# A change to a kernel

A Trainium2 kernel in raw Bass. Each change is traced through the code before it is run; then its result is given, and at the end why.

## The inputs

From the reference program:

~~~python
kernel_name = 'mk_adaln_d1_jaxref_r8_570c22'
~~~

The reference program's inputs, by name, type and shape:

~~~text
L0_attn_x: float32 [8, 512, 128]
L0_attn_Wq: float32 [128, 128]
L0_attn_Wkv: float32 [256, 128]
L0_attn_Wo: float32 [128, 128]
L0_ffn_Wqkv: float32 [6, 128, 3072]
L0_ffn_q_scale: float32 [6, 64]
L0_ffn_k_scale: float32 [6, 64]
L0_ffn_Wo: float32 [6, 1024, 128]
L0_ffn_ln_g: float32 [6, 128]
L0_ffn_ln_b: float32 [6, 128]
L0_ffn_W1: float32 [6, 128, 682]
L0_ffn_b1: float32 [6, 682]
L0_ffn_W2: float32 [6, 341, 128]
L0_ffn_b2: float32 [6, 128]
L0_c: float32 [8, 128]
L0_wmod: float32 [128, 768]
~~~

## The kernel

This version passes the check below. Parts that the changes do not touch are left out, as marked.

~~~python
from contextlib import ExitStack
import numpy as np
import concourse.bass as bass
from concourse import mybir
ALU = mybir.AluOpType
ACT = mybir.ActivationFunctionType
AX = mybir.AxisListType
F32 = mybir.dt.float32
F32R = mybir.dt.float32r
P = 128
BATCH, N, DIM = 8, 512, 128
TILES = N // P
XW = N + 1
DEPTH, HEADS, DH, WIN = 6, 16, 64, 32
INNER = HEADS * DH
IC = INNER // P
# ... lines 17 to 32 left out
C_DEN = C_ROT + TILES * 2 * 2 * DH
# ... lines 34 to 37 left out
C_ONE = C_THREE + 2 * HEADS
# ... lines 39 to 46 left out
def shape_constants():
# ... lines 48 to 57 left out
    half = np.arange(0, DH, 2, dtype=np.float32)
    inv_freq = (np.float32(1.0) / np.float32(10000.0) ** (half / np.float32(DH))).astype(np.float32)
    pos = np.arange(N, dtype=np.float32)
    freqs = (pos[:, None] * inv_freq[None, :]).astype(np.float64)
    base = ((half + np.float32(0.4 * DH)) / np.float32(1.4 * DH)).astype(np.float64)
    scale = base[None, :] ** ((pos.astype(np.float64)[:, None] - N // 2) / (WIN // 2))
    cos, sin = (np.concatenate([f(freqs)] * 2, -1) for f in (np.cos, np.sin))
    sin[:, :DH // 2] *= -1.0
    scale = np.concatenate([scale, scale], -1)
    tables = 0.5 * np.stack([np.concatenate([f * scale * 8.0, f / scale], -1) for f in (cos, sin)], 1)
    c[:, C_ROT:C_DEN] = tables.reshape(TILES, P, 2 * 2 * DH).transpose(1, 0, 2).reshape(P, -1)
# ... lines 69 to 80 left out
def constant_views(consts):
    width = 2 * 2 * DH
    return {
# ... lines 84 to 87 left out
        "rot_base": [[consts[:, C_ROT + t * width + i * 2 * DH:C_ROT + t * width + (i + 1) * 2 * DH] for i in range(2)]
# ... lines 89 to 99 left out
def local_stack(nc, w, LAYERS, const_sb, xT, x_done, w_split, tables):
# ... lines 101 to 103 left out
    def alive(u, d):
        return not isinstance(u, int) or 0 <= u + d < NU
# ... lines 106 to 120 left out
    LOW, HIGH = slice(0, DH), slice(DH, P)
# ... lines 122 to 132 left out
    def cols_of(a):
        return slice(a * INNER, (a + 1) * INNER)
    def heads_of(a):
        return slice(a * HEADS, (a + 1) * HEADS)
    with ExitStack() as ctx:
        def sb(name, shape, dtype=F32):
            return ctx.enter_context(nc.sbuf_tensor("st_" + name, shape, dtype))
        def sem(name):
            return ctx.enter_context(nc.semaphore("st_" + name))
        wqkv = sb("wqkv", [P, 3, 2, INNER], F32R)
        wo = sb("wo", [P, IC, P])
        w1 = sb("w1", [P, 2 * HID])
        w2 = sb("w2", [P, HC, P])
        ln_g = sb("ln_g", [P, LAYERS])
        ln_b = sb("ln_b", [P, LAYERS])
        b1 = sb("b1", [P, LAYERS, 2 * HC])
        b2 = sb("b2", [P, LAYERS])
# ... lines 150 to 156 stand in the diff
        v_tok = sb("v_tok", [P, 2, INNER])
        v_bd = sb("v_bd", [P, 2, WPT, 2, INNER // 2])
        qT = sb("qT", [P, 2, INNER])
        k_bd = sb("k_bd", [P, IC, 2, WIN + N])
        s = sb("s", [P, 2, INNER])
        mx = sb("mx", [P, 2, HEADS])
        den = sb("den", [P, 2, 2, HEADS])
        probT = sb("probT", [P, INNER])
        o = sb("o", [P, INNER])
        oT = sb("oT", [P, INNER])
# ... lines 167 to 171 left out
        ps = ctx.enter_context(nc.psum_tensor("st_ps", [P, NBANKS * BANK], F32))
# ... lines 173 to 178 left out
        KINDS = ("q", "k", "z", "v", "tq", "tk", "pt", "sim", "o", "m1", "m2", "h", "y", "ot")
        PER_UNIT = {k: {"m1": 1, "m2": 1, "h": HC, "y": 1}.get(k, TILES) for k in KINDS}
        ready = {k: sem(k + "_ready") for k in KINDS}
        qk_ready = [ready["q"], ready["k"]]
        taken = {k: sem(k + "_taken") for k in KINDS if k not in ("q", "k")}
        squared, rot_read, rot_done, normed = (
            [sem(f"{k}_{a}") for a in "qk"] for k in ("squared", "rot_read", "rot_done", "normed"))
        ss_sum, ss_ready, rn_ready, rn_final = (sem(k) for k in ("ss_sum", "ss_ready", "rn_ready", "rn_final"))
        xs_high, xs_ready = sem("xs_high"), sem("xs_ready")
        max_ready, shifted, exp_ready, den_ready = sem("max_ready"), sem("shifted"), sem("exp_ready"), sem("den_ready")
        ff_squared, ff_rstd, ff_xn = sem("ff_squared"), sem("ff_rstd"), sem("ff_xn")
        gelu_ready = sem("gelu_ready")
        ff_gain, ff_newton, pool_own = sem("ff_gain"), sem("ff_newton"), sem("pool_own")
        def jobs_of(t):
# ... lines 193 to 203 stand in the diff
        FIRST_BANK = {job: banks[0] for job, banks in zip(JOBS, BANKS)}
        def slot_of(kind, d, index):
            first = FIRST_BANK[(kind, d, index)] * BANK
            return ps[:, first:min(first + INNER, NBANKS * BANK)]
        def slot_free(eng, u, at):
            held, back = set(BANKS[at]), at
            while held:
                back -= 1
                over, i = divmod(back, len(JOBS))
# ... lines 213 to 219 left out
                if kind in ("q", "k"):
                    eng.wait_ge(squared[kind == "k"], count)
# ... lines 222 to 233 left out
        with nc.Block() as block:
            @block.sync
            def _(sp):
                for dst, src in ((ln_g, "ln_g"), (ln_b, "ln_b"), (b1[:, :, :].rearrange("p l c -> p (l c)"), "b1"), (b2, "b2")):
                    sp.dma_start(dst[:, :], w[src]).then_inc(small_in, 16)
                def load_wqkv(layer, kind):
                    a = "qkv".index(kind)
                    src = w_split[layer * 3 + a, :, :] if isinstance(layer, int) \
                        else w_split[bass.ds(layer * 3 + a, 1), :, :].rearrange("l p n -> p (l n)")
                    sp.dma_start(wqkv[:, a, :, :].bitcast(F32).rearrange("p a n -> p (a n)"), src)\
# ... lines 244 to 246 left out
                def load_wo(layer):
                    src = one("wo", layer)
                    src = src.rearrange("(c p) n -> p c n", p=P) if isinstance(layer, int) else src.rearrange("l (c p) n -> p (l c) n", p=P)
                    sp.dma_start(wo[:, :, :], src).then_inc(wo_in, 16)
# ... lines 251 to 258 left out
                def load_table(layer, t):
                    src = tables[layer, :, t, :] if isinstance(layer, int) \
                        else tables[bass.ds(layer, 1), :, t, :].rearrange("l p n -> p (l n)")
                    sp.dma_start(rot[:, t, :, :].rearrange("p a d -> p (a d)"), src).then_inc(rot_in[t], 16)
                def spread_v(u, t):
                    par = t % 2
                    sp.wait_ge(taken["v"], tiles_done(u, 0, t))
                    sp.wait_ge(ready["o"], tiles_done(u, 0, t))
                    for a in range(2) if t else ():
                        cols = slice(a * INNER // 2, (a + 1) * INNER // 2)
                        sp.dma_start(v_bd[a * 2 * WIN:a * 2 * WIN + WIN, par, 0, a, :],
                                     v_tok[P - WIN:P, 1 - par, cols]).then_inc(carry_in[par], 16)
                    for a in range(2):
                        rows = slice(a * 2 * WIN, (a + 1) * 2 * WIN)
                        cols = slice(a * INNER // 2, (a + 1) * INNER // 2)
                        for g in range(1, WPT):
                            sp.dma_start(v_bd[rows, par, g, a, :], v_tok[(g - 1) * WIN:(g + 1) * WIN, par, cols])\
                              .then_inc(vbd_in[par], 16)
                        sp.dma_start(v_bd[a * 2 * WIN + WIN:(a + 1) * 2 * WIN, par, 0, a, :], v_tok[0:WIN, par, cols])\
                          .then_inc(vbd_in[par], 16)
                def unit(u, layer=None, what=None):
                    for t in range(TILES):
# ... lines 281 to 288 left out
                        if what == "wqkv" and t == TILES - 1:
                            for kind in "qk":
# ... lines 291 to 317 left out
            def _(pe):
                pe.wait_ge(zeroed, 2)
                pe.sem_inc(ready["o"], 2)
                def unit(u):
                    for t in range(TILES):
                        at = STARTS[t]
                        for i, ((kind, d, index), _) in enumerate(jobs_of(t)):
# ... lines 325 to 327 left out
                            out = slot_of(kind, d, index)
                            par = index % 2
                            if kind in ("q", "k", "v"):
# ... lines 331 to 334 left out
                                for c in range(2):
                                    for n, (x_part, w_part) in enumerate(PASSES):
                                        rhs = wqkv[:, "qkv".index(kind), w_part, :]
                                        if kind == "v":
                                            rhs = rhs.rearrange("p (h a d) -> p a h d", a=2, d=DH)[:, c, :, :]
                                        else:
                                            rhs = rhs[:, c * 512:(c + 1) * 512]
                                        last = pe.matmul(out[:, c * 512:(c + 1) * 512],
                                                         xs[:, x_part, t * P:(t + 1) * P], rhs,
                                                         start=(n == 0), stop=(n == len(PASSES) - 1))
                            elif kind == "z":
                                pe.wait_ge(taken["ot"], tiles_done(u, d, index))
                                pe.wait_ge(wo_in, layer_of(u, d) * 16 + 16)
                                for c in range(IC):
                                    last = pe.matmul(out[:, 0:P], wo[:, c, :], oT[:, c * P:(c + 1) * P],
# ... lines 350 to 356 stand in the diff
                                pe.wait_ge(exp_ready, tiles_done(u, d, index))
                                for c in range(IC):
                                    last = pe.transpose(out[:, c * P:(c + 1) * P], s[:, par, c * P:(c + 1) * P], ident)
                            elif kind == "sim":
                                pe.wait_ge(taken["tk"], tiles_done(u, d, index))
                                pe.wait_ge(taken["tq"], tiles_done(u, d, index))
                                for c in range(IC):
                                    for g in range(WPT):
                                        key = index * P + g * WIN
                                        last = pe.matmul(
                                            out[g * WIN:(g + 1) * WIN, c * P:(c + 1) * P],
                                            qT[:, par, c * P + g * WIN:c * P + (g + 1) * WIN],
                                            k_bd[:, c, :, key:key + 2 * WIN], start=True, stop=True)
                            elif kind == "o":
                                pe.wait_ge(taken["pt"], tiles_done(u, d, index))
                                pe.wait_ge(vbd_in[par], spread_count(u, d, index))
                                if index:
                                    pe.wait_ge(carry_in[par], carry_count(u, d, index))
                                for c in range(IC):
                                    for g in range(WPT):
                                        last = pe.matmul(
                                            out[g * WIN:(g + 1) * WIN, c * P:(c + 1) * P],
                                            probT[:, c * P + g * WIN:c * P + (g + 1) * WIN],
                                            v_bd[:, par, g, :, c * DH:(c + 1) * DH], start=True, stop=True)
                            elif kind == "ot":
# ... lines 382 to 384 left out
                            elif kind == "m1":
# ... lines 386 to 388 left out
                            elif kind == "m2":
# ... lines 390 to 409 left out
            def _(act):
# ... lines 411 to 413 left out
                def round_half(u, d, half):
# ... lines 415 to 418 left out
                    cols = slice(half * 2 * P, (half + 1) * 2 * P)
                    act.activation(xs[:, 0, cols], columns_of(batch_of(u, d), half * 2 * P, 2 * P), ACT.Copy)\
# ... lines 421 to 423 left out
                def unit(u):
                    for t in range(TILES):
                        n = tiles_done(u, 0, t)
                        start = isinstance(u, int)
                        def square(a):
                            act.wait_ge(qk_ready[a], n)
                            if not (start and n < 2):
                                act.wait_ge(rot_done[a], n - 1)
                            act.activation(qk_sq[:, cols_of(a)], slot_of("qk"[a], 0, t), ACT.Square).then_inc(squared[a], 1)
                        def reciprocal_norm():
                            act.wait_ge(ss_ready, n)
                            if not (start and n < 3):
                                act.wait_ge(normed[1], n - 2)
                            r = rn[:, t % 2, :]
                            act.activation(r, ss[:, t % 2, :], ACT.Ln, scale=SS_SCALE).then_inc(rn_ready, 1)
                            act.wait_ge(rn_ready, 2 * n - 1)
                            act.activation(r, r, ACT.Exp, bias=rn_shift, scale=-0.5).then_inc(rn_ready, 1)
                        d1, t1 = divmod(t - 1, TILES)
                        d2, t2 = divmod(t - 2, TILES)
# ... lines 443 to 445 left out
                        if alive(u, d1):
                            act.wait_ge(ready["tq"], n - 1)
                            if not (start and n < 4):
                                act.wait_ge(ready["sim"], n - 3)
                            act.activation(qT[:, t1 % 2, :], slot_of("tq", d1, t1), ACT.Copy).then_inc(taken["tq"], 1)
                        if alive(u, 0):
                            square(1)
                        if alive(u, d1):
                            act.wait_ge(ready["tk"], n - 1)
                            src = slot_of("tk", d1, t1).rearrange("p (c n) -> p c n", n=P)
                            for a in range(2):
# ... lines 457 to 465 stand in the diff
                            if t1 and not (start and n < 2):
                                act.wait_ge(carry_in[t1 % 2], carry_count(u, d1, t1))
# ... lines 468 to 473 stand in the diff
                            round_half(u, 0, 1)
                        if alive(u, d3):
                            act.wait_ge(ready["ot"], n - 3)
# ... lines 477 to 489 stand in the diff
                                act.wait_ge(ready["m2"], units_done(u, -2))
                            act.activation(xc2[:, :], xc[:, :], ACT.Square).then_inc(ff_squared, 1)
                        if t == 0 and alive(u, -2):
                            act.wait_ge(taken["m2"], units_done(u, -2))
                            if alive(u, -3):
                                act.wait_ge(ff_xn, units_done(u, -3))
                            act.activation(rstd[:, :], var[:, :], ACT.Ln).then_inc(ff_rstd, 1)
                            act.wait_ge(ff_rstd, units_done(u, -2, 2, 0))
                            act.activation(rstd[:, :], rstd[:, :], ACT.Exp, scale=-0.5).then_inc(ff_rstd, 1)
                        if t == 1 and alive(u, -2):
                            for j in range(HC):
# ... lines 501 to 504 left out
                                gate = slot_of("h", -2, j)[0:rows, 512:512 + N]
# ... lines 506 to 510 left out
            def _(dve):
# ... lines 512 to 516 left out
                def remainder_half(u, d, half):
                    dve.wait_ge(xs_high, halves_done(u, d, half))
                    cols = slice(half * 2 * P, (half + 1) * 2 * P)
                    dve.tensor_tensor(xs[:, 1, cols], columns_of(batch_of(u, d), half * 2 * P, 2 * P),
                                      xs[:, 0, cols].bitcast(F32), ALU.subtract).then_inc(xs_ready, 1)
                remainder_half(0, 0, 0)
                remainder_half(0, 0, 1)
                def unit(u):
                    start = isinstance(u, int)
                    for t in range(TILES):
                        n = tiles_done(u, 0, t)
                        d2, t2 = divmod(t - 2, TILES)
                        if t == 1 and alive(u, -2):
                            dve.wait_ge(ff_rstd, units_done(u, -2, 2, 1))
                            dve.scalar_tensor_tensor(xc[:, :], xc[:, :], column(ln_g, P, layer_of(u, -2)), rstd[:, :],
# ... lines 532 to 550 stand in the diff
                                   .then_inc(ss_ready, 1)
                            src = slot_of("qk"[a], 0, t).rearrange("p (h g d) -> p h g d", h=HEADS, g=2)
                            dst = qk_sq[:, cols].rearrange("p (h g d) -> p h g d", h=HEADS, g=2)
                            for g in range(2):
                                sines = rot[:, t, 1, a * DH + g * (DH // 2):a * DH + (g + 1) * (DH // 2)]
                                last = dve.tensor_tensor(dst[:, :, g, :], src[:, :, 1 - g, :],
                                                         sines.unsqueeze(1).to_broadcast([P, HEADS, DH // 2]), ALU.mult)
                            last.then_inc(rot_read[a], 1)
                        if alive(u, 0):
                            rotate(0)
# ... lines 561 to 565 left out
                        d1, t1 = divmod(t - 1, TILES)
                        if alive(u, d1):
                            par = t1 % 2
                            dve.wait_ge(ready["sim"], n - 1)
                            if not (start and n < 4):
                                dve.wait_ge(ready["pt"], n - 3)
                            scores = s[:, par, :].rearrange("p (h k) -> p h k", h=HEADS)
                            dve.tensor_tensor(scores, slot_of("sim", d1, t1).rearrange("p (h k) -> p h k", h=HEADS),
                                              mask[0 if t1 == 0 else 1].unsqueeze(1).to_broadcast([P, HEADS, 2 * WIN]),
# ... lines 575 to 580 stand in the diff
                                dve.wait_ge(ready["h"], units_done(u, -2, HC, HC - 1))
                            dve.tensor_tensor(xc[:, :], columns_of(batch_of(u, -1), 0, N), slot_of("m1", -1, 0)[:, 0:N],
                                              ALU.subtract).then_inc(taken["m1"], 1)
                        if t == 0 and alive(u, -2):
                            dve.wait_ge(ready["m2"], units_done(u, -2))
                            dve.tensor_scalar(var[:, :], slot_of("m2", -2, 0)[:, 0:N], LN_EPS, None,
                                              ALU.add).then_inc(taken["m2"], 1)
                        if t == 2 and alive(u, -2):
                            dve.wait_ge(ready["y"], units_done(u, -2))
                            for rows, first in ((LOW, 0), (HIGH, 1)):
                                x = columns_of(batch_of(u, -2), first, N, rows)
                                last = dve.scalar_tensor_tensor(x, slot_of("y", -2, 0)[rows, 0:N],
                                                                column(b2, rows, layer_of(u, -2)), x, ALU.add, ALU.add)
                            last.then_inc(taken["y"], 1)
                            dve.wait_ge(taken["y"], units_done(u, -2))
                            dve.sem_inc(x_done, 1)
                        if t == 1 and alive(u, -2):
                            dve.wait_ge(ff_newton, units_done(u, -2, 4, 3))
                            dve.tensor_scalar(xc[:, :], xc[:, :], 0.5, column(ln_b, P, layer_of(u, -2)), ALU.mult,
                                              ALU.add).then_inc(ff_xn, 1)
                        d3, t3 = divmod(t - 3, TILES)
                        if alive(u, d3):
                            dve.wait_ge(ready["z"], n - 3)
                            for rows, first in ((LOW, 0), (HIGH, 1)):
                                x = columns_of(batch_of(u, d3), t3 * P + first, P, rows)
# ... lines 606 to 617 stand in the diff
                                dve.wait_ge(ready["ot"], n - 3)
                            dve.tensor_tensor(
                                o[:, :].rearrange("p (h d) -> p h d", h=HEADS),
                                slot_of("o", d2, t2).rearrange("p (h d) -> p h d", h=HEADS),
                                den[:, t2 % 2, 1, :].unsqueeze(2).to_broadcast([P, HEADS, DH]),
                                ALU.mult).then_inc(taken["o"], 1)
                        if t == 1 and alive(u, -2):
                            for j in range(HC):
                                rows = min(P, HID - j * P)
                                dve.wait_ge(gelu_ready, units_done(u, -2, HC, j))
                                dve.scalar_tensor_tensor(hid[0:rows, j, :], slot_of("h", -2, j)[0:rows, 0:N],
                                                         column(b1, rows, layer_of(u, -2), j), hid[0:rows, j, :],
                                                         ALU.add, ALU.mult).then_inc(taken["h"], 1)
                loop(dve, unit, ST_FILL.get('dve', 0))
            @block.gpsimd
            def _(pool):
                pool.wait_ge(small_in, 64)
                def unit(u):
                    start = isinstance(u, int)
                    for t in range(TILES):
                        n = tiles_done(u, 0, t)
                        par = t % 2
# ... lines 640 to 646 stand in the diff
                            chain = 3 * n - 3
                            pool.tensor_tensor(w_, r, r, ALU.mult).then_inc(pool_own, 1)
                            pool.wait_ge(pool_own, chain + 1)
                            pool.tensor_tensor(w_, w_, q, ALU.mult).then_inc(pool_own, 1)
                            pool.wait_ge(pool_own, chain + 2)
                            pool.tensor_tensor(w_, three[:, :], w_, ALU.subtract).then_inc(pool_own, 1)
# ... lines 653 to 659 stand in the diff
                                               ALU.mult).then_inc(normed[a], 1)
                        if t == 1 and alive(u, -2):
                            chain = units_done(u, -2, 4, 0)
                            pool.wait_ge(ff_rstd, units_done(u, -2, 2, 1))
                            pool.tensor_tensor(xc2[:, :], rstd[:, :], rstd[:, :], ALU.mult).then_inc(ff_newton, 1)
                            pool.wait_ge(ff_newton, chain)
                            pool.tensor_tensor(xc2[:, :], xc2[:, :], var[:, :], ALU.mult).then_inc(ff_newton, 1)
                            pool.wait_ge(ff_newton, chain + 1)
                            pool.tensor_tensor(xc2[:, :], three[:, 0:1].to_broadcast([P, N]), xc2[:, :], ALU.subtract)\
# ... lines 669 to 671 left out
                            pool.tensor_tensor(xc[:, :], xc[:, :], xc2[:, :], ALU.mult).then_inc(ff_newton, 1)
# ... lines 673 to 679 left out
                        if alive(u, d):
                            pool.wait_ge(max_ready, n - 1)
                            scores = s[:, tt % 2, :].rearrange("p (h k) -> p h k", h=HEADS)
                            pool.tensor_tensor(scores, scores, mx[:, tt % 2, :].unsqueeze(2).to_broadcast([P, HEADS, 2 * WIN]),
                                               ALU.subtract).then_inc(shifted, 1)
# ... lines 685 to 698 left out
def modulated_attention(nc, w, const_sb, mod, xT, x_done, x1_dram, w_split, tables):
# ... lines 700 to 704 left out
    def alive(b, d):
        return not isinstance(b, int) or 0 <= b + d < BATCH
# ... lines 707 to 710 left out
    with ExitStack() as ctx:
        def sb(name, shape, dtype=F32):
            return ctx.enter_context(nc.sbuf_tensor("at_" + name, shape, dtype))
        def sem(name):
            return ctx.enter_context(nc.semaphore("at_" + name))
        def bank(name, n=1):
# ... lines 717 to 741 left out
        qk_scale = sb("qk_scale", [P, 2, DEPTH, 2 * DH])
        rot = sb("rot", [P, TILES, 2, 2 * DH])
        w_raw = sb("w_raw", [P, INNER])
        w_parts = sb("w_parts", [P, 2, INNER], F32R)
        ps_s = [bank(f"s{i}") for i in range(UNITS)]
        ps_t = bank("t", UNITS)
        ps_m = [bank("m0"), bank("m1")]
# ... lines 749 to 756 left out
        squared, root, newton, gained, normed = (
            [sem(f"{k}_{i}") for i in range(2)] for k in ("squared", "root", "newton", "gained", "normed"))
# ... lines 759 to 761 left out
        t_ready, exp_ready, rden_own = (sem(k) for k in ("t_ready", "exp_ready", "rden_own"))
        M_JOBS = [(0, 0, "den", -1, 1), (0, 1, "mt", -1, 3), (1, 0, "q", 0, 1), (1, 1, "rd", -1, 1), (2, 0, "k", 0, 1),
                  (3, 0, "round", -1, 2), (3, 1, "x", 1, 0), (4, 0, "den", -1, 2), (4, 1, "mt", 0, 0),
                  (5, 0, "q", 0, 2), (5, 1, "rd", -1, 2), (6, 0, "k", 0, 2), (6, 1, "mean0", 1, 0),
                  (7, 0, "round", -1, 3), (8, 0, "den", -1, 3), (8, 1, "mt", 0, 1), (9, 0, "rd", -1, 3),
                  (9, 0, "q", 0, 3), (9, 1, "v", 0, 0), (10, 0, "var0", 1, 0), (10, 0, "k", 0, 3),
                  (10, 1, "wo", -1, 0), (11, 0, "round", 0, 0), (11, 1, "mean1", -1, 0), (12, 0, "den", 0, 0),
                  (12, 1, "mt", 0, 2), (12, 1, "var1", -1, 0), (13, 0, "q", 1, 0), (13, 1, "rd", 0, 0),
                  (14, 0, "k", 1, 0), (15, 0, "round", 0, 1)]
        PER = {"q": GROUPS, "k": GROUPS, "round": GROUPS, "mt": GROUPS, "den": GROUPS, "rd": GROUPS,
# ... lines 772 to 774 left out
        ready, taken = ({k: sem(f"{k}_{what}") for k in PER} for what in ("ready", "taken"))
# ... lines 776 to 789 left out
        with nc.Block() as block:
            @block.sync
            def _(sp):
                for dst, src in ((cT[:, :], w["cT"]), (wmod[:, :], w["wmod"]),
                                 (wqk_in[:, :, :, :].rearrange("p a g n -> p (a g n)"), w["wqk"]),
                                 (wv[:, :], w["wv"]), (wo[:, :, :], w["a_wo"])):
                    sp.dma_start(dst, src).then_inc(w_in, 16)
# ... lines 797 to 802 left out
                def store_tables(layer):
                    sp.wait_ge(tables_done, layer * TILES + TILES)
                    sp.dma_start(tables[bass.ds(layer, 1), :, :, :].rearrange("l p t n -> p (l t) n"),
                                 rot[:, :, :, :].rearrange("p t a d -> p t (a d)")).then_inc(tables_out, 16)
# ... lines 807 to 810 left out
                def load(b):
                    sp.wait_ge(ready["x"], b)
                    src = w["x"][b, :, :].rearrange("(t p) d -> p t d", p=P) if isinstance(b, int) \
                        else w["x"][bass.ds(b, 1), :, :].rearrange("b (t p) d -> p (b t) d", p=P)
                    sp.dma_start(x_tok[:, :, :], src).then_inc(x_in, 16)
                def split_weights(layer, a):
                    sp.wait_ge(split_done, layer * 3 + (a + 1))
                    sp.dma_start(w_raw[:, :], w["wqkv"][bass.ds(layer, 1), :, a * INNER:(a + 1) * INNER]
# ... lines 819 to 836 left out
            def _(pe):
# ... lines 838 to 862 left out
                def scores_by_key(b, d, h, u):
# ... lines 864 to 866 left out
                    if not (isinstance(b, int) and b + d == 0 and h == 0):
                        pe.wait_ge(exp_ready, count(b, d, AH * UNITS, (h - 1) * UNITS + u))
# ... lines 869 to 876 left out
                def m_product(b, job):
# ... lines 878 to 889 left out
                    if kind == "round":
                        pe.wait_ge(exp_ready, count(b, d, AH * UNITS, (GROUP * g + GROUP) * UNITS - 1))
# ... lines 892 to 903 left out
                    elif kind == "den":
# ... lines 905 to 908 left out
                    elif kind == "rd":
                        pe.wait_ge(taken["den"], count(b, d, GROUPS, g))
# ... lines 911 to 935 left out
                    else:
                        second = kind == "var1"
                        pe.wait_ge(squared[second], count(b, d, 1, 0))
# ... lines 939 to 961 left out
            def _(act):
                act.preload_act_table_set(EXP_LN_SET)
                act.wait_ge(w_in, 80)
                act.activation(silu[:, 0, :], cT[:, :], ACT.Exp, scale=-1.0).then_inc(exp_c, 1)
                act.activation(ident_r[:, :], ident, ACT.Copy).then_inc(rounded, 1)
                act.activation(causal_r[:, :], causal, ACT.Copy).then_inc(rounded, 1)
                def take(b, job):
                    kind, d, g = job
                    src = m_bank(kind, g)
                    if kind in ("q", "k"):
# ... lines 972 to 977 left out
                        if kind == "q":
                            act.activation(high[:, :], src[:, :], ACT.Copy).then_inc(high_ready, 1)
                        else:
                            act.activation(high[:, :], src[:, :], ACT.Identity, bias=one_k).then_inc(high_ready, 1)
                    elif kind == "round":
# ... lines 983 to 985 left out
                        act.activation(aT[:, g, :], src[:, :], ACT.Identity, bias=eps_den).then_inc(taken["round"], 1)
                    elif kind == "v":
# ... lines 988 to 991 left out
                        act.activation(v_pad[:, :, :, 0:AD].rearrange("p t h d -> p (t h) d"),
                                       src[:, :].rearrange("p (a d) -> p a d", d=AD), ACT.Copy).then_inc(taken["v"], 1)
                    elif kind in ("mean0", "mean1"):
# ... lines 995 to 999 left out
                        act.activation(sq[:, second, :], xc[:, second, :], ACT.Square).then_inc(squared[second], 1)
                    elif kind in ("var0", "var1"):
# ... lines 1002 to 1005 left out
                        act.activation(rstd[:, second, :], rstd[:, second, :], ACT.Exp, scale=-0.5).then_inc(root[second], 1)
                def exponentials(b, d, h, u):
# ... lines 1008 to 1010 left out
                    act.activation(probT[:, h % PROBT_BUFS, UNIT_COLS[u]], ps_t[:, UNIT_COLS[u]], ACT.Exp,
                                   scale=float(AD) ** -0.5).then_inc(exp_ready, 1)
# ... lines 1013 to 1046 left out
            def _(dve):
# ... lines 1048 to 1059 left out
                dve.tensor_scalar(silu[:, 0, :], silu[:, 0, :], 1.0, None, ALU.add).then_inc(zeroed, 1)
                dve.wait_ge(zeroed, 4)
                dve.reciprocal(silu[:, 0, :], silu[:, 0, :]).then_inc(zeroed, 1)
                dve.wait_ge(zeroed, 5)
                dve.tensor_tensor(silu[:, 1, :], cT[:, :], silu[:, 0, :], ALU.mult).then_inc(silu_ready, 1)
# ... lines 1065 to 1068 left out
                for j in (CA, CB):
                    dve.tensor_scalar(mod[:, j, :], mod[:, j, :], 1.0, None, ALU.add).then_inc(mod_done, 1)
                    step += 1
                for j in (GA, GB):
                    g = mod[:, j, :]
                    dve.wait_ge(mod_done, step)
                    dve.tensor_scalar(sign[:, :], g, 0.0, 2.0, ALU.is_ge, ALU.mult).then_inc(mod_done, 1)
                    dve.wait_ge(mod_done, step + 1)
                    dve.tensor_scalar(sign[:, :], sign[:, :], -1.0, None, ALU.add).then_inc(mod_done, 1)
                    dve.wait_ge(mod_done, step + 2)
                    dve.tensor_tensor(g, g, sign[:, :], ALU.mult).then_inc(mod_done, 1)
                    dve.wait_ge(mod_done, step + 3)
                    dve.scalar_tensor_tensor(g, g, 0.25, sign[:, :], ALU.max, ALU.mult).then_inc(mod_done, 1)
# ... lines 1082 to 1089 left out
                def gain(b, d, second):
                    centred = xc[:, second, :]
                    dve.wait_ge(root[second], count(b, d, 2, 1))
                    dve.scalar_tensor_tensor(centred, centred, modulation(b, d, CB if second else CA), rstd[:, second, :],
                                             ALU.mult, ALU.mult).then_inc(gained[second], 1)
                def finish_norm(b, d, second):
                    dve.wait_ge(normed[second], count(b, d, 1, 0))
                    if second:
                        for rows, first in ((slice(0, DH), 0), (slice(DH, P), 1)):
                            last = dve.tensor_scalar(columns_of(b, d, rows, first), xc[rows, 1, :], 0.5,
                                                     modulation(b, d, SB, rows), ALU.mult, ALU.add)
                        last.then_inc(x_done, 1)
                    else:
# ... lines 1103 to 1105 left out
                        dve.tensor_scalar(hT[:, :], xc[:, 0, :], 0.5, modulation(b, d, SA),
                                          ALU.mult, ALU.add).then_inc(h_ready, 1)
                def take(b, job):
                    kind, d, g = job
                    src = m_bank(kind, g)
                    if kind in ("q", "k"):
# ... lines 1112 to 1115 left out
                        dve.scalar_tensor_tensor(dst[:, g, :], high[:, :].bitcast(F32), low, src[:, :],
                                                 ALU.mult, ALU.add).then_inc(taken[kind], 1)
                    elif kind == "mt":
                        dve.wait_ge(ready["mt"], count(b, d, GROUPS, g))
                        dve.tensor_tensor(q4[:, g, :], src[:, :], q4[:, g, :].bitcast(F32), ALU.add).then_inc(taken["mt"], 1)
                    elif kind == "den":
                        dve.wait_ge(ready["den"], count(b, d, GROUPS, g))
                        if not (isinstance(b, int) and b + d == 0 and g == 0):
                            dve.wait_ge(ready["rd"], count(b, d, GROUPS, g - 1))
                        dve.reciprocal(rden[:, :, :].rearrange("p i c -> p (i c)"), src[:, 0:TILES * GROUP]).then_inc(rden_own, 1)
                        dve.wait_ge(rden_own, count(b, d, GROUPS, g))
                        dve.tensor_copy(rden_rows[:, :, :].rearrange("p i (c r) -> p (i c) r", r=GP),
                                        rden[:, :, :].rearrange("p i c -> p (i c)").unsqueeze(2).to_broadcast([P, TILES * GROUP, GP]))\
                           .then_inc(taken["den"], 1)
                    elif kind == "rd":
                        dve.wait_ge(ready["rd"], count(b, d, GROUPS, g))
                        dve.tensor_tensor(aT[:, g, :], aT[:, g, :], src[:, :], ALU.mult).then_inc(taken["rd"], 1)
                    elif kind == "wo":
                        dve.wait_ge(ready["wo"], count(b, d, 1, 0))
                        dve.wait_ge(x1_out, count(b, d, 1, 0) * 16)
                        dve.scalar_tensor_tensor(x1[:, :], src[:, :], modulation(b, d, GA), columns_of(b, d),
                                                 ALU.mult, ALU.add).then_inc(taken["wo"], 1)
                    elif kind == "x":
                        dve.wait_ge(ready["x"], count(b, d, 1, 0))
                        dve.tensor_copy(xr[:, :], src[:, :]).then_inc(taken["x"], 1)
                        dve.wait_ge(taken["x"], count(b, d, 1, 0))
                        dve.tensor_copy(columns_of(b, d), xr[:, :])
                    elif kind in ("mean0", "mean1"):
# ... lines 1144 to 1146 left out
                        dve.tensor_tensor(xc[:, kind == "mean1", :], (xr if kind == "mean0" else x1)[:, :], src[:, :],
                                          ALU.subtract)\
                           .then_inc(taken[kind], 1)
                    elif kind in ("var0", "var1"):
                        dve.wait_ge(ready[kind], count(b, d, 1, 0))
                        dve.tensor_scalar(var[:, kind == "var1", :], src[:, :], LN_EPS, None, ALU.add).then_inc(taken[kind], 1)
                def maximum(b, h, u):
# ... lines 1154 to 1157 left out
                    for i, at in ROW_UNITS[u]:
                        last = dve.tensor_reduce(nmx[:, g % 2, i, c:c + 1], ps_s[u][:, at:at + (i + 1) * P],
                                                 AX.X, ALU.max, negate=True)
# ... lines 1161 to 1166 left out
                def batch(b):
                    for s in range(AH):
                        for u in range(UNITS):
# ... lines 1170 to 1175 left out
                            took = {0: jobs_at(s - 1, 0, "q", "k") +
                                    jobs_at(s - 1, 1, "mt", "rd", "x", "wo", "mean0", "mean1", "var0", "var1"),
                                    1: (), 2: jobs_at(s, 0, "den", "rd", "var0")}[u]
# ... lines 1179 to 1191 left out
            def _(pool):
# ... lines 1193 to 1196 left out
                def rotary_tables(layer, t):
                    if t == 0:
                        pool.wait_ge(tables_out, layer * 16 + 16)
                    for part in range(2):
                        last = pool.tensor_tensor(rot[:, t, part, :], rot_base[t][part],
                                                  qk_scale[:, part, bass.ds(layer, 1), :].rearrange("p l d -> p (l d)"), ALU.mult)
                    last.then_inc(tables_done, 1)
                def split(layer, a):
                    pool.wait_ge(raw_in, layer * 48 + (16 * a + 16))
                    pool.wait_ge(parts_out, layer * 48 + (16 * a + 16))
                    pool.tensor_tensor(w_parts[:, 0, :], w_raw[:, :], one.to_broadcast([P, INNER]), ALU.mult).then_inc(high_done, 1)
# ... lines 1208 to 1210 left out
                def newton_step(b, d, second):
# ... lines 1212 to 1214 left out
                    pool.tensor_tensor(square, root_, root_, ALU.mult).then_inc(newton[second], 1)
                    pool.wait_ge(newton[second], chain + 1)
                    pool.tensor_tensor(square, square, variance, ALU.mult).then_inc(newton[second], 1)
                    pool.wait_ge(newton[second], chain + 2)
                    pool.tensor_tensor(square, three[:, 0:1].to_broadcast([P, N]), square, ALU.subtract).then_inc(newton[second], 1)
                    pool.wait_ge(newton[second], chain + 3)
                    pool.wait_ge(gained[second], count(b, d, 1, 0))
                    pool.tensor_tensor(centred, centred, square, ALU.mult).then_inc(normed[second], 1)
                def pick(b, d, h):
# ... lines 1224 to 1228 left out
                    pool.tensor_tensor(qs[:, h % QS_BUFS, :], q4[:, g, :].bitcast(F32), strips[:, c:c + 1].to_broadcast([P, N]),
                                       ALU.mult).then_inc(picked, 1)
# ... lines 1231 to 1244 left out
def last_residual(nc, const_sb, mod, xT, x1_dram, out):
    ident = const_sb["ident"]
    GB = 5
    with ExitStack() as ctx:
# ... lines 1249 to 1254 left out
        with nc.Block() as block:
# ... lines 1256 to 1264 left out
            def _(dve):
                dve.wait_ge(x1_in, 16)
                for b in range(BATCH):
                    for rows, first in ((slice(0, DH), b * XW), (slice(DH, P), b * XW + 1)):
                        last = dve.scalar_tensor_tensor(y[rows, b, :], xT[rows, first:first + N], mod[rows, GB, b:b + 1],
                                                        x1[rows, b, :], ALU.mult, ALU.add)
# ... lines 1271 to 1283 left out
def adaln_block(nc, w, out):
    with ExitStack() as ctx:
# ... lines 1286 to 1288 left out
        w_split = nc.dram_tensor("wqkv_parts", [DEPTH * 3, P, 2 * INNER], F32, kind="Internal").ap()
        tables = nc.dram_tensor("rotary_tables", [DEPTH, P, TILES, 4 * DH], F32, kind="Internal").ap()
# ... lines 1291 to 1302 left out
def _layouts(inputs):
# ... lines 1304 to 1316 left out
    swap = [np.concatenate([s[:, DH // 2:], s[:, :DH // 2]], 1) for s in (q_scale, k_scale)]
# ... lines 1318 to 1339 left out
~~~

## The check

Each version is built for the chip and then run in the instruction-level simulator with its race detector on. The run must end, and the outputs must be finite and agree with the reference within bounds. A version can fail by a data race, a semaphore race, a deadlock, NaN or inf, wrong values, a read of memory that it has not written, or a refusal by the build. The simulator fills memory that was never written with NaN and refuses most reads of bytes that still belong to an earlier tile.

## Change 1, to the kernel above

~~~diff
--- before.py
+++ after.py
@@ -150,7 +150,7 @@
         rot = sb("rot", [P, TILES, 2, 2 * DH])
         xs = sb("xs", [P, 2, N], F32R)
         qk_sq = sb("qk_sq", [P, 2 * INNER])
-        qk_rot = sb("qk_rot", [P, 2 * INNER])
+        qk_rot = sb("qk_rot", [P, 2, 2 * INNER])
         ss = sb("ss", [P, 2, 2 * HEADS])
         rn = sb("rn", [P, 2, 2 * HEADS])
         nt = sb("nt", [P, 4, 2 * HEADS])
@@ -193,11 +193,11 @@
             def tile(kind, back, *banks):
                 d, tt = divmod(t - back, TILES)
                 return (kind, d, tt), banks
-            feed = {3: [(("m1", -1, 0), (7,))], 0: [(("m2", -2, 0), (7,))], 1: [], 2: [(("y", -2, 0), (7,))]}[t]
+            feed = {3: [(("m1", -1, 0), (1,))], 0: [(("m2", -2, 0), (1,))], 1: [], 2: [(("y", -2, 0), (1,))]}[t]
             hidden = [(("h", -2, j), H_BANKS[j]) for j in range(HC)] if t == 1 else []
             return [tile("q", 0, 0, 1), tile("tq", 1, 2, 3), tile("k", 0, 4, 5), tile("tk", 1, 6, 7),
-                    tile("v", 0, 2, 3), tile("ot", 3, 0, 1), tile("pt", 2, 6, 7), tile("sim", 1, 2, 3), *feed,
-                    tile("z", 3, 6), tile("o", 2, 4, 5), *hidden]
+                    tile("v", 0, 2, 3), tile("ot", 3, 0, 1), tile("sim", 1, 6, 7), tile("pt", 2, 2, 3), *feed,
+                    tile("z", 3, 0), tile("o", 2, 4, 5), *hidden]
         JOBS = [job for t in range(TILES) for job, _ in jobs_of(t)]
         BANKS = [banks for t in range(TILES) for _, banks in jobs_of(t)]
         STARTS = [sum(len(jobs_of(i)) for i in range(t)) for t in range(TILES)]
@@ -350,7 +350,7 @@
                                                      start=(c == 0), stop=(c == IC - 1))
                             elif kind in ("tq", "tk"):
                                 pe.wait_ge(normed[kind == "tk"], tiles_done(u, d, index))
-                                src = qk_rot[:, (kind == "tk") * INNER:(1 + (kind == "tk")) * INNER]
+                                src = qk_rot[:, par, (kind == "tk") * INNER:(1 + (kind == "tk")) * INNER]
                                 for c in range(IC):
                                     last = pe.transpose(out[:, c * P:(c + 1) * P], src[:, c * P:(c + 1) * P], ident)
                             elif kind == "pt":
@@ -457,9 +457,6 @@
                                 rows = slice(a * DH, (a + 1) * DH)
                                 last = act.activation(k_bd[rows, :, a, WIN + t1 * P:WIN + (t1 + 1) * P], src[rows, :, :], ACT.Copy)
                             last.then_inc(taken["tk"], 1)
-                        if alive(u, d2):
-                            act.wait_ge(shifted, n - 2)
-                            act.activation(s[:, t2 % 2, :], s[:, t2 % 2, :], ACT.Exp).then_inc(exp_ready, 1)
                         if alive(u, 0):
                             par = t % 2
                             act.wait_ge(ready["v"], n)
@@ -468,6 +465,9 @@
                             if not (start and n < 3):
                                 act.wait_ge(vbd_in[par], spread_count(u, d2, t2))
                             act.activation(v_tok[:, par, :], slot_of("v", 0, t), ACT.Copy).then_inc(taken["v"], 1)
+                        if alive(u, d2):
+                            act.wait_ge(shifted, n - 2)
+                            act.activation(s[:, t2 % 2, :], s[:, t2 % 2, :], ACT.Exp).then_inc(exp_ready, 1)
                         if t == 2 and alive(u, 1):
                             round_half(u, 1, 0)
                         if t == 0 and alive(u, 0) and alive(u, -1):
@@ -477,13 +477,13 @@
                             if not (start and n < 5):
                                 act.wait_ge(ready["z"], n - 4)
                             act.activation(oT[:, :], slot_of("ot", d3, t3), ACT.Copy).then_inc(taken["ot"], 1)
+                        if alive(u, 0):
+                            reciprocal_norm()
                         if alive(u, d2):
                             act.wait_ge(ready["pt"], n - 2)
                             if not (start and n < 4):
                                 act.wait_ge(ready["o"], n - 1)
                             act.activation(probT[:, :], slot_of("pt", d2, t2), ACT.Copy).then_inc(taken["pt"], 1)
-                        if alive(u, 0):
-                            reciprocal_norm()
                         if t == 3 and alive(u, -1):
                             act.wait_ge(taken["m1"], units_done(u, -1))
                             if alive(u, -2):
@@ -532,19 +532,20 @@
                                                      ALU.mult, ALU.mult).then_inc(ff_gain, 1)
                         def rotate(a):
                             par, cols, heads = t % 2, cols_of(a), heads_of(a)
-                            dve.wait_ge(squared[a], n)
+                            dve.wait_ge(qk_ready[a], n)
                             if a == 0:
                                 dve.wait_ge(rot_in[t], layer_of(u, 0) * 16 + 16)
+                            if not (start and n < 3):
+                                dve.wait_ge(ready[("tq", "tk")[a]], n - 2)
+                            dve.tensor_tensor(
+                                qk_rot[:, par, cols].rearrange("p (h d) -> p h d", d=DH),
+                                slot_of("qk"[a], 0, t).rearrange("p (h d) -> p h d", d=DH),
+                                rot[:, t, 0, a * DH:(a + 1) * DH].unsqueeze(1).to_broadcast([P, HEADS, DH]), ALU.mult)
+                            dve.wait_ge(squared[a], n)
                             if not (start and n < 3):
                                 dve.wait_ge(normed[a], n - 2)
                             dve.tensor_reduce(nt[:, 2 + par, heads], qk_sq[:, cols].rearrange("p (h d) -> p h d", d=DH),
                                               AX.X, ALU.add).then_inc(ss_sum, 1)
-                            if not (start and n < 2):
-                                dve.wait_ge(ready[("tq", "tk")[a]], n - 1)
-                            dve.tensor_tensor(
-                                qk_rot[:, cols].rearrange("p (h d) -> p h d", d=DH),
-                                slot_of("qk"[a], 0, t).rearrange("p (h d) -> p h d", d=DH),
-                                rot[:, t, 0, a * DH:(a + 1) * DH].unsqueeze(1).to_broadcast([P, HEADS, DH]), ALU.mult)
                             dve.wait_ge(ss_sum, 2 * n - 1 + a)
                             if a == 1:
                                 dve.tensor_scalar(ss[:, par, :], nt[:, 2 + par, :], NORM_FLOOR, None, ALU.max)\
@@ -575,6 +576,12 @@
                                               ALU.add).then_inc(taken["sim"], 1)
                             dve.wait_ge(taken["sim"], n - 1)
                             dve.tensor_reduce(mx[:, par, :], scores, AX.X, ALU.max).then_inc(max_ready, 1)
+                        if alive(u, d2):
+                            dve.wait_ge(exp_ready, n - 2)
+                            dve.tensor_reduce(den[:, t2 % 2, 0, :], s[:, t2 % 2, :].rearrange("p (h k) -> p h k", h=HEADS),
+                                              AX.X, ALU.add).then_inc(den_ready, 1)
+                            dve.wait_ge(den_ready, 2 * (n - 2) - 1)
+                            dve.reciprocal(den[:, t2 % 2, 1, :], den[:, t2 % 2, 0, :]).then_inc(den_ready, 1)
                         if t == 3 and alive(u, -1):
                             dve.wait_ge(ready["m1"], units_done(u, -1))
                             if alive(u, -2):
@@ -606,12 +613,6 @@
                                 last = dve.tensor_tensor(x, slot_of("z", d3, t3)[rows, 0:P], x, ALU.add)
                             last.then_inc(taken["z"], 1)
                         if alive(u, d2):
-                            dve.wait_ge(exp_ready, n - 2)
-                            dve.tensor_reduce(den[:, t2 % 2, 0, :], s[:, t2 % 2, :].rearrange("p (h k) -> p h k", h=HEADS),
-                                              AX.X, ALU.add).then_inc(den_ready, 1)
-                            dve.wait_ge(den_ready, 2 * (n - 2) - 1)
-                            dve.reciprocal(den[:, t2 % 2, 1, :], den[:, t2 % 2, 0, :]).then_inc(den_ready, 1)
-                        if alive(u, d2):
                             dve.wait_ge(ready["o"], n)
                             dve.wait_ge(den_ready, 2 * (n - 2))
                             if not (start and n < 4):
@@ -640,7 +641,7 @@
                         def rotate(a):
                             cols = cols_of(a)
                             pool.wait_ge(rot_read[a], n)
-                            pool.tensor_tensor(qk_rot[:, cols], qk_rot[:, cols], qk_sq[:, cols], ALU.add).then_inc(rot_done[a], 1)
+                            pool.tensor_tensor(qk_rot[:, par, cols], qk_rot[:, par, cols], qk_sq[:, cols], ALU.add).then_inc(rot_done[a], 1)
                         def reciprocal_norms():
                             pool.wait_ge(rn_ready, 2 * n)
                             r, q, w_ = (x[:, par, :] for x in (rn, ss, nt))
@@ -653,7 +654,7 @@
                             pool.wait_ge(pool_own, chain + 3)
                             pool.tensor_tensor(r, r, w_, ALU.mult).then_inc(rn_final, 1)
                         def normalise(a):
-                            view = qk_rot[:, cols_of(a)].rearrange("p (h d) -> p h d", d=DH)
+                            view = qk_rot[:, par, cols_of(a)].rearrange("p (h d) -> p h d", d=DH)
                             pool.wait_ge(rn_final, n)
                             pool.wait_ge(rot_done[a], n)
                             pool.tensor_tensor(view, view, rn[:, par, heads_of(a)].unsqueeze(2).to_broadcast([P, HEADS, DH]),
~~~

### Trace

1. Hunks in order.
- `qk_rot` becomes `[P, 2, 2 * INNER]`, adding 8192 bytes per partition.
- Job table: the feeds move from bank 7 to 1, `sim` from 2,3 to 6,7, `pt` from 6,7 to 2,3 and `z` from 6 to 0. `sim` now precedes `pt`.
- PE `tq`/`tk` reads `qk_rot[:, par, ...]`.
- ACT Exp moves behind the `v` copy.
- ACT `reciprocal_norm` moves ahead of the `pt` copy.
- DVE `rotate`: the cosine multiply moves first, behind `qk_ready[a]`, and its tq/tk wait becomes n - 2. `squared[a]` is awaited afterwards.
- DVE `den` reduce and reciprocal move up, behind the `sim` block.
- Pool `rotate` and `normalise` index `par`.

2. Space. The full total cannot be formed, because the feed-forward buffers, the constants and xT are declared in left-out lines. The large printed buffers were about 162,000 bytes before the change: wqkv 24,576, v_bd 32,768, k_bd 34,816, qk_sq 8,192 and the rest. Adding 8,192 gives about 170,000, against the roughly 208 KiB the Trainium skill's SBUF page calls usable. Nothing printed shows an overflow.

3. Are the two `qk_rot` halves matched? At t=0, n=1, DVE writes par 0 and Pool adds and normalises par 0. At t=1, PE `tq` has index 0, so it reads par 0 while DVE writes par 1. At n=3, DVE writes par 0 again behind `ready["tq"] >= 1`, which is tile 1's transpose. At a middle tile n=10 it waits for 8, the last user of that half. Since transposes follow `normed`, Pool's accesses to that half are finished too. The wait from n - 1 to n - 2 is right for two halves.

4. The removed order around `qk_sq`: ACT writes squares, DVE reduces behind `squared[a] >= n`, then waits `ss_sum >= 2n-1+a` before writing the sines there. For n=1 the waits are 1 and 2; for n=5 they are 9 and 10, and the increments match. ACT's next square waits `rot_done[a] >= n-1`, after Pool has read the sines. This data dependence closes. Pool waits `rot_read[a]`, incremented by the last sine multiply, with the cosine multiply several DVE instructions earlier and the held `ss_sum` wait between. That closes as well.

5. The PSUM source of the cosine multiply. ACT does `act.wait_ge(qk_ready[a], n)` and then `act.activation(qk_sq[:, cols_of(a)], slot_of("qk"[a], 0, t), ACT.Square)`. DVE now does `dve.wait_ge(qk_ready[a], n)` and then the multiply with `slot_of("qk"[a], 0, t)` as input. Both read banks 0,1 for q and 4,5 for k, over all 128 partitions. Does anything order the two reads?
At n=1 ACT waits only for `q_ready >= 1`. DVE waits for that and for `rot_in[0]`, an event from a DMA, not from ACT. At n=3 DVE also waits `ready["tq"] >= 1`, an earlier tile. ACT has `rot_done[0] >= 2`, also an earlier tile.
`squared[a] >= n` stands below the multiply, so it orders only the reduce and the sines. ACT does not wait on any DVE signal of this tile before the square. The two reads are therefore unordered.

6. Does read against read matter? The Trainium skill's PSUM page says ScalarE and VectorE on one bank × quadrant at once raise `PSUM_COLLISION`, reads against reads included, and that the colliding reads mostly return wrong data. The banks and quadrants are identical here, and both engines are released by the same PE increment. In the kernel before the change, `dve.wait_ge(squared[a], n)` preceded every DVE read of the slot, so it closed this pair.

7. Bank hand-over. `slot_free` walks back over `BANKS`, so the new table is followed automatically, although its lines 213 to 219 and 222 to 233 are partly left out. At t=1: v follows tq on 2,3, sim follows tk on 6,7 (which sim awaits anyway through `taken["tk"]`), pt follows v on 2,3, and feed and z follow ot on 1 and 0. The slots used, `[:, 0:N]` in bank 1 and `[:, 0:P]` in bank 0, stay inside one bank. `H_BANKS` is left out.

8. Deadlock. PE `pt` needs `exp_ready` n - 2. Exp now follows the `v` copy, which needs `ready["v"] >= n`, issued by PE ahead of `pt`. The copy's carry and spread waits concern tiles n - 1 and n - 2, whose SP gates on `ready["o"]` (two initial counts) are met in earlier iterations. `reciprocal_norm` needs `ss_ready >= n` from DVE's `rotate`, which precedes the later DVE work; the placing of `rotate(1)` is left out. No cycle appears.

9. The moved `den` block. It waits `exp_ready >= n-2` and `den_ready >= 2(n-2)-1`; at n=3 that is 1 and 1, and the `o` multiply later waits 2. `s[:, t2 % 2]` is next overwritten by DVE's own sim add one iteration later, behind `ready["pt"]`; the reciprocal's wait on `den_ready` shows the reduce completed. The den half is reused after two tiles, with the DVE multiply for `o` finished before PE's later `ot`. This is sound.

10. Weighing. Buffer halves, counts and bank rotation hold. The one open pair is Square on ACT against the cosine multiply on DVE, on q's and k's banks, from the first tile on, with no semaphore between. A bank conflict counted as a race is the expected first failure. The remaining doubt is whether the detector reports two reads, since their values agree when nothing collides.

Verdict before the run: it fails with a data race (chance of passing: 42 in 100).

### Result

The version failed with a data race.

~~~text
PsumBankConflict: PSUM bank conflict (core 0): DVE READ(st_ps) and the earlier Activation READ(st_ps) both use PSUM bank 0, partitions 0-31, and nothing orders them: the earlier instruction is Activation instruction #702 and engine DVE is only synchronized with Activation instructions through #701.
Prior Instruction I-7714 : ACT Activation wait:S[st_q_ready]>=1 out=[dt.float32@st_qk_sq_set:[[2048, 128], [1, 1024]]] in=[dt.float32@st_ps_set:[[4096, 128], [1, 1024]], 0, 1, 0] func=ActivationFunctionType.Square  update:S[st_squared_q]++1
Current Instruction I-8372 : DVE TensorTensor wait:S[st_rot_in0]>=16 out=[dt.float32@st_qk_rot_set:[[4096, 128], [1, 1024]]] in=[dt.float32@st_ps_set:[[4096, 128], [1, 1024]], dt.float32@st_rot_set:[[1024, 128], [0, 16], [1, 64]]] op=AluOpType.mult 
~~~

## Trying a fix

Step 5 found it: ACT #702, Square on `q_ready >= 1`, and DVE's cosine multiply I-8372, waiting on `rot_in0 >= 16`, both read bank 0. The multiply must wait for `squared[a] >= n`; moving that existing wait up covers q and k without another semaphore.

~~~diff
--- before.py
+++ after.py
@@ -533,5 +533,5 @@
                         def rotate(a):
                             par, cols, heads = t % 2, cols_of(a), heads_of(a)
-                            dve.wait_ge(qk_ready[a], n)
+                            dve.wait_ge(squared[a], n)
                             if a == 0:
                                 dve.wait_ge(rot_in[t], layer_of(u, 0) * 16 + 16)
@@ -542,5 +542,4 @@
                                 slot_of("qk"[a], 0, t).rearrange("p (h d) -> p h d", d=DH),
                                 rot[:, t, 0, a * DH:(a + 1) * DH].unsqueeze(1).to_broadcast([P, HEADS, DH]), ALU.mult)
-                            dve.wait_ge(squared[a], n)
                             if not (start and n < 3):
                                 dve.wait_ge(normed[a], n - 2)
~~~

`squared[a] >= n` places every DVE read of the q and k slots after Square, and Square itself follows `qk_ready[a]`. Square needs only `rot_done[a] >= n - 1`, from the previous tile, so no cycle arises. Counts and space stay as they are. The remaining risk is a second fault in the new bank table or the moved Exp and `den` blocks, since `slot_free` and `H_BANKS` are partly or wholly left out; passing is still likely. Chance of passing: 84 in 100.

The patched version passed the check.

The run confirms that the moved wait cures the fault in the simulator; the patched version was not run on a chip. It orders both reads of q's and k's slots. It gives up the change's overlap of the cosine multiply with Square, while the doubled `qk_rot`, the bank table and the moved blocks stay. The cosine multiply still stands before the reduce. The rule asks only for an order between the two reads, so the "must" in the try is too strict. A semaphore raised by the multiply and awaited by Square would give the other order; that form was not run.

## Why change 1 failed

The deciding rule is the Trainium skill's PSUM page, which the message applies: two engines may not access one bank and quadrant at once, reads against reads included. In the kernel before the change `dve.wait_ge(squared[a], n)` opened `rotate`, ahead of every DVE read of the slot.

A chip would be harmed if the reads overlap: the page measures `PSUM_COLLISION` and mostly wrong data for colliding reads.

The trace in hindsight. Steps 5 and 6 decided it, down to the instructions and the missing `squared` wait.

In step 2, the printed buffers of `local_stack` whose shapes are known, excluding those sized by HID, HC or LAYERS, add up to 159,104 before the change and 167,296 after it. Step 7 is false in "At t=1 ... feed and z follow ot on 1 and 0": `feed` is `[]` at t=1, and of the two only `z` follows there, on bank 0.

The result settles step 10's doubt: the detector does report two reads. The patched version keeps the doubled `qk_rot`, the new bank table and the moved Exp, `reciprocal_norm` and `den` blocks, so the conclusions of steps 3, 7, 8 and 9 hold in the simulator for these hunks taken together. Steps 7 and 8 rested partly on left-out lines (`slot_free`, `H_BANKS`, the placing of `rotate(1)`).

To carry over. When a PSUM read is moved ahead of a wait on another engine's semaphore, check whether that wait also kept the two engines off the same bank and quadrant, even if both only read. A shared wait on the producing matmul releases both readers and does not order one against the other.
